# A change to a kernel

A Trainium2 kernel in raw Bass for eight cores. Each change is traced through the code before it is run; then its result is given, and at the end why.

## The inputs

From the reference program:

~~~python
kernel_name = 'mk_cond_resid_d2_seqx_r8_f7ff6c'
~~~

The reference program's inputs, by name, type and shape, before any split over the cores:

~~~text
x: float32 [128, 32, 512]
itok_B_78_3631: int32 [128]
itok_B_2_6: int32 [128]
L0_cond_log_dt: float32 [32]
L0_cond_C: float32 [32, 64, 2]
L0_cond_log_A_real: float32 [32, 64]
L0_cond_A_imag: float32 [32, 64]
L0_cond_D: float32 [32]
L1_cond_W_gate: float32 [1376, 512]
L1_cond_W_up: float32 [1376, 512]
L1_cond_W_down: float32 [512, 1376]
L1_cond_A_gate: float32 [1, 16, 16, 512]
L1_cond_B_gate: float32 [1, 16, 1376, 16]
L1_cond_A_up: float32 [1, 16, 16, 512]
L1_cond_B_up: float32 [1, 16, 1376, 16]
L1_cond_A_down: float32 [1, 16, 16, 1376]
L1_cond_B_down: float32 [1, 16, 512, 16]
~~~

## The kernel

This version passes the check below. Parts that the changes do not touch are left out, as marked.

~~~python
from contextlib import ExitStack
import concourse.bass as bass
from concourse import mybir
F32 = mybir.dt.float32
F16 = mybir.dt.float16
I32 = mybir.dt.int32
ALU = mybir.AluOpType
ACT = mybir.ActivationFunctionType
P = 128
CORES = 8
NB_ALL, NH, NL = 128, 32, 512
NB = NB_ALL // CORES
TOK = NB * NH
NST = 64
FF = 1376
R = 16
NAD = 16
KL = NL // P
FT = (FF + P - 1) // P
# ... lines 20 to 27 stand in the diff
KZ = 2 * CHUNK + NL
STRIP = KZ - CHUNK
# ... lines 30 to 35 stand in the diff
O_SCALE = S_ACT * S_W
assert S_T * S_W == 0.5 * G_SCALE and S_T2 * S_W == 0.5 * O_SCALE
TWO_PI = 6.283185307179586
# ... lines 39 to 42 left out
TURN = 6.283185
# ... lines 44 to 47 left out
EXP_C = [0.00139411, 0.00836917, 0.04166635, 0.16666505, 0.5, 1.0]
WP = 2 * KL * P
WD0 = 2 * KL * FF
# ... lines 51 to 57 stand in the diff
assert sorted(ORDER) == list(range(len(PIECES))) and len(SPLIT_AT) == FT
C_PAR, C_D = 0, 5 * NH
C_LAG = C_D + NH
C_LPOS = C_LAG + NE
C_TMASK = C_LPOS + XCOL
C_HPI = C_TMASK + GT
# ... lines 64 to 68 left out
N_SMALL = C_ID + P
# ... lines 70 to 72 left out
NEARLY = 3
BANKS = ((0, 1), (2, 3), (6, 7), (5, 4))
WARM = (28, 22)
AHEAD = 8
DOWN_BANK = (4, 0, 1, 2, 3)
def build(nc, small, ints, xr, xa, wall, a_tab, b_tab, ad_tab, bd_tab, out):
    ctx = ExitStack()
    with ctx:
        def sb(name, shape, dt):
            return ctx.enter_context(nc.sbuf_tensor(name, shape, dt))
        def sem(name):
            return ctx.enter_context(nc.semaphore(name))
        kd = nc.dram_tensor("kd", [NHG * 2, KZ * HG], F16, kind="Internal").ap()
        small_sb = sb("small_sb", [P, N_SMALL], F32)
        ints_sb = sb("ints_sb", [P, N_INT], I32)
        idx = sb("idx", [P, NIDX], I32)
# ... lines 89 to 108 stand in the diff
        XR = NH * 4 * NB * 2
        xr_hl = early[:, 0:2 * XR].rearrange("p (e h n) -> p e h n", e=2, h=NH)
        xr_h, xr_l = xr_hl[:, 0], xr_hl[:, 1]
        strips2 = early[:, 2 * XR:2 * XR + 2 * HG * STRIP].rearrange("p (s n h) -> p s n h", s=2, h=HG)
        strips_late = ad_hl[:].rearrange("p q m e b r -> p (q m e b r)")[:, 0:HG * STRIP]
        strips = [strips2[:, 0], strips2[:, 1], strips_late.rearrange("p (n h) -> p n h", h=HG), strips2[:, 0]]
        act = early[:, 0:2 * FT * TOK].rearrange("p (m e n) -> p m e n", m=FT, e=2)
# ... lines 116 to 141 stand in the diff
            c0[0] += n
            assert c0[0] <= 62 * NH
            return chain[:, c0[0] - n:c0[0]]
# ... lines 145 to 149 left out
        lpos = small_sb[:, C_LPOS:C_TMASK]
# ... lines 151 to 166 left out
        def term(x4, o, i):
            return x4[:, (2 * o + i) * NH:(2 * o + i + 1) * NH]
        ps = ctx.enter_context(nc.psum_tensor("ps", [P, 8, 512], F32))
        K_BANK = (0, 1, 2, 3)
        Y_BANK = (4, 5, 6, 4)
# ... lines 172 to 178 stand in the diff
        s_xa = [sem(f"x_in{g}") for g in range(NHG)]
        s_xr = [sem(f"xr_in{i}") for i in range(NHG)]
        s_w = [sem(f"w_in{i}") for i in range(NRAW)]
        s_gb = [sem(f"b_in{i}") for i in range(2)]
        s_idx, s_zero, s_issued = sem("idx_ready"), sem("zeros_ready"), sem("gather_issued")
        s_v, s_a = sem("vector_step"), sem("trig_ready")
        s_mag, s_exp = sem("decay_exponents_ready"), sem("decays_ready")
        s_theta, s_fac2 = sem("angles_ready"), sem("second_factors_ready")
        s_k, s_kh, s_kl = [sem(n) for n in ("kernels_summed", "kernel_high", "kernel_low")]
        s_kz = sem("kernel_zeros_stored")
        s_kw = [sem(f"kernel_stored{i}") for i in range(NHG)]
        s_strip = [sem(f"strips_in{i}") for i in range(NHG)]
        s_xrh, s_xrs, s_xrc = [sem(n) for n in ("xr_high", "xr_scaled", "xr_copied")]
        s_xrl, s_xrd = sem("xr_low"), sem("last_xr_low")
        s_y, s_ym, s_x1, s_xh, s_xl = [sem(n) for n in ("conv_done", "conv_masked", "x1_ready", "x1_high", "x1_low")]
# ... lines 194 to 211 stand in the diff
            n = PIECES[ORDER[i]][1]
            return wraw[:, i % NRAW, 0:n]
        def split_views(i):
# ... lines 215 to 220 left out
            return ORDER.index(piece) + 1
        def turned_a(i, half):
# ... lines 223 to 234 stand in the diff
        def strip_load(eng, g, e):
            src = bass.AP(kd.tensor, (g * 2 + e) * KZ * HG, [[HG, CHUNK], [1, STRIP * HG]])
            eng.dma_start(strips[g][e * CHUNK:(e + 1) * CHUNK].rearrange("p n h -> p (n h)"),
# ... lines 238 to 241 left out
        def _(dve):
            v = nc.vector
            at = V
            def op(name, ins):
                at[name] = len(at) + 1
                ins.then_inc(s_v, 1)
            def after(name):
                dve.wait_ge(s_v, at[name])
            def bc(x, m):
                return x.unsqueeze(2).to_broadcast([x.shape[0], x.shape[1], m])
            stt, ts, tt = v.scalar_tensor_tensor, v.tensor_scalar, v.tensor_tensor
            between = [
# ... lines 254 to 256 left out
                ("c10", lambda: ts(term(c4, 1, 0), c_b, -2.0, None, ALU.mult)),
                ("a_im2", lambda: tt(u3, a_im, a_im, ALU.mult)),
# ... lines 259 to 269 stand in the diff
                    if name == "c00":
                        dve.wait_ge(s_small, 16 * N_SMALL_DMA)
                    if name in needs:
# ... lines 273 to 412 left out
            def xr_copy(q):
                if q < NHG - 1:
                    dve.wait_ge(s_xrl, q + 1)
                else:
                    dve.wait_ge(s_xrd, 1)
                heads = slice(q * HG, (q + 1) * HG)
                v.tensor_copy(xr_hl[CHUNK:P, :, heads].rearrange("p e h n -> p e (h n)"),
                              xr_hl[0:CHUNK, :, heads].rearrange("p e h n -> p e (h n)")).then_inc(s_xrc, 1)
            def xr_low(q):
                dve.wait_ge(s_xrh, q + 1)
                heads = slice(q * HG, (q + 1) * HG)
                v.scalar_tensor_tensor(xr_l[0:CHUNK, heads].rearrange("p h n -> p (h n)"),
                                       xr_raw[:, q * XR // NHG:(q + 1) * XR // NHG], S_X,
                                       xr_h[0:CHUNK, heads].rearrange("p h n -> p (h n)"),
                                       ALU.mult, ALU.subtract).then_inc(s_xrd, 1)
# ... lines 428 to 438 left out
            xr_copy(1)
            def w_low(i):
# ... lines 441 to 457 stand in the diff
                    v.scalar_tensor_tensor(a_part(1, i, half), turned_a(i, half), S_W, a_part(0, i, half), ALU.mult,
# ... lines 459 to 522 stand in the diff
                v.scalar_tensor_tensor(bd_hl[:, 1], bd_raw, S_W, bd_hl[:, 0], ALU.mult, ALU.subtract).then_inc(s_bdl, 1)
            done = EARLY
            for m in range(FT):
                rows = slice(0, fsize(m))
# ... lines 527 to 530 left out
                v.scalar_tensor_tensor(af[rows, m % 2], ps[rows, BANKS[m % len(BANKS)][1], :], S_ACT / G_SCALE,
                                       sg[rows, m % 2], ALU.mult, ALU.mult).then_inc(s_af, 1)
                dve.wait_ge(s_acth, m + 1)
                v.tensor_tensor(act[rows, m, 1], af[rows, m % 2], act[rows, m, 0], ALU.subtract).then_inc(s_actl, 1)
                for _ in SPLIT_AT[m]:
                    w_low(done)
                    done += 1
                if m == 8:
# ... lines 539 to 553 stand in the diff
        @block.scalar
        def _(act_e):
            s = nc.scalar
            def xr_high(q):
                raw = xr_raw[:, q * XR // NHG:(q + 1) * XR // NHG]
                act_e.wait_ge(s_xr[q], 16)
                s.activation(xr_h[0:CHUNK, q * HG:(q + 1) * HG].rearrange("p h n -> p (h n)"), raw, ACT.Copy,
                             scale=S_X).then_inc(s_xrh, 1)
            def xr_scaled(q):
                raw = xr_raw[:, q * XR // NHG:(q + 1) * XR // NHG]
                act_e.wait_ge(s_xrh, q + 1)
                s.activation(raw, raw, ACT.Copy, scale=S_X).then_inc(s_xrs, 1)
            def w_high(i):
                hi, _ = split_views(i)
                p = ORDER[i]
                act_e.wait_ge(s_w[i % NRAW], 16 * (i // NRAW + 1))
# ... lines 570 to 576 stand in the diff
                s.activation(sin_t[i][:, :, FAC1], theta[i][:, :, FAC1], ACT.Sin, scale=-TURN).then_inc(s_a, 1)
                s.activation(sin_t[i][:, :, FAC2], theta[i][:, :, FAC2], ACT.Sin, bias=bias2,
                             scale=-TURN).then_inc(s_a, 1)
                act_e.wait_ge(s_v, V[f"size{i}"])
                s.activation(cos_t[i], turns[i][:, :, FAC1], ACT.Sin, bias=half_pi, scale=-TURN).then_inc(s_a, 1)
            def decays(i):
                act_e.wait_ge(s_mag, i + 1)
                s.activation(mag[i], mag[i], ACT.Exp).then_inc(s_exp, 1)
            def kernel_high(i):
                act_e.wait_ge(s_k, i + 1)
# ... lines 587 to 593 stand in the diff
            act_e.wait_ge(s_v, V["turn_step"])
            s.activation(sin1, th1, ACT.Sin, scale=-TURN).then_inc(s_a, 1)
            s.activation(cos1, ab1, ACT.Sin, bias=half_pi, scale=-TURN).then_inc(s_a, 1)
# ... lines 597 to 603 stand in the diff
            xr_high(2)
            sines(2)
            kernel_high(1)
            sines(3)
            act_e.wait_ge(s_kl, 2)
# ... lines 609 to 613 left out
            act_e.wait_ge(s_kl, 3)
            kernel_store(s, 2)
            kernel_high(3)
# ... lines 617 to 654 stand in the diff
                act_e.wait_ge(s_gu, m + 1)
                if m >= 2:
                    act_e.wait_ge(s_af, m - 1)
                s.activation(sg[rows, m % 2], ps[rows, BANKS[m % len(BANKS)][0], :], ACT.Silu,
                             scale=1 / G_SCALE).then_inc(s_sg, 1)
                act_e.wait_ge(s_af, m + 1)
                s.activation(act[rows, m, 0], af[rows, m % 2], ACT.Copy).then_inc(s_acth, 1)
# ... lines 662 to 664 left out
                if m == 4:
                    act_e.wait_ge(s_gad, 16 * NB)
                    for q in range(NGRP):
                        raw = ad_raw[:, q * G4:(q + 1) * G4]
                        s.activation(ad_hl[:, q, :, 0].rearrange("p m b r -> p b m r"),
                                     raw.rearrange("p b (m r) -> p b m r", r=R), ACT.Copy,
                                     scale=S_W).then_inc(s_adh, 1)
                        act_e.wait_ge(s_adh, q + 1)
                        s.activation(raw, raw, ACT.Copy, scale=S_W).then_inc(s_ads, 1)
                if m == 8:
                    act_e.wait_ge(s_gbd, 16 * NGRP)
# ... lines 676 to 682 stand in the diff
            def kernel_sum(i):
                pe.wait_ge(s_v, V[f"factors{i}"])
                pe.wait_ge(s_fac2, i + 1)
                for h in range(HG):
                    mm(ps[0:CA, K_BANK[i], h:HG * CC:HG], g1[i][:, h, :], fac2[i][:, h, :],
                       start=(h == 0), stop=False, skip_group_check=True)
                mm(ps[0:CA, K_BANK[i], 0:HG], onehot, d_row[:, i * HG:(i + 1) * HG],
# ... lines 690 to 696 stand in the diff
            def conv(g, heads=range(HG)):
                pe.wait_ge(s_xrc, g + 1)
                if g == 2:
                    pe.wait_ge(s_al, 2)
                if g == 3:
                    pe.wait_ge(s_x1, 1)
                pe.wait_ge(s_strip[g], 32)
                for hh in heads:
                    h = g * HG + hh
                    for o in range(-1, 2 * KL - 1):
# ... lines 707 to 719 stand in the diff
                f = fsize(m)
                pe.wait_ge(s_wl, split_count(m))
                if m >= len(BANKS):
                    pe.wait_ge(s_af, m - len(BANKS) + 1)
                for g in halves:
                    if BANKS[m % len(BANKS)][g] == T_BANK:
                        pe.wait_ge(s_tf, 1)
                    o = ps[0:f, BANKS[m % len(BANKS)][g], :]
# ... lines 728 to 734 stand in the diff
            def early_gate_up(m, hg):
                heads = slice(hg * HG, (hg + 1) * HG)
# ... lines 737 to 762 stand in the diff
                if i == 0:
                    pe.wait_ge(s_small, 16 * N_SMALL_DMA)
                else:
                    pe.wait_ge(s_kl, 2)
                for c in range(2 * KL):
                    k, g = c // 2, c % 2
                    bank = ps[:, A_BANK[i] + k // 2, :].rearrange("p (k q g n) -> p k q g n", k=2, q=2, g=2)
                    last = mm(bank[:, k % 2, :, g],
                              a_rows[:, i, g * NL + k * P:g * NL + (k + 1) * P], eye,
                              start=(c % 4 == 0), stop=(c % 4 == 3), skip_group_check=True)
                last.then_inc(s_at, 1)
# ... lines 774 to 789 left out
            pe.wait_ge(s_xl, NHG)
            for q in range(NGRP):
                for k in range(KL):
# ... lines 793 to 813 stand in the diff
                lora_up(m)
            def lora_down_in(m):
                kf = fsize(m)
                for q in range(NGRP):
# ... lines 818 to 839 stand in the diff
            for m in range(AHEAD):
                pe.wait_ge(s_actl, m + 1)
                lora_down_in(m)
            for k in range(2):
                pe.wait_ge(s_af, DOWN_AFTER[k] + 1)
                for m in range(AHEAD):
                    if k == 0:
                        pe.wait_ge(s_wl, split_count(FT + m * NL // WP))
                    down(k, m)
            for m in range(AHEAD, FT):
                pe.wait_ge(s_actl, m + 1)
                lora_down_in(m)
                pe.wait_ge(s_wl, split_count(FT + m * NL // WP))
# ... lines 853 to 857 left out
            pe.wait_ge(s_t2l, 1)
# ... lines 859 to 865 left out
        def _(sp):
            sp.dma_start(small_sb[:, C_PAR:C_D], small[:, C_PAR:C_D]).then_inc(s_par, 16)
            sp.dma_start(small_sb[:, C_D:], small[:, C_D:]).then_inc(s_small, 16)
            sp.dma_start(ints_sb[:], ints).then_inc(s_small, 16)
            def w_load(i):
                c, n = PIECES[ORDER[i]]
                if i >= NRAW:
                    sp.wait_ge(s_wl, i - NRAW + 1)
                sp.dma_start(raw_view(i), wall[:, c:c + n]).then_inc(s_w[i % NRAW], 16)
            for q in range(NHG):
                n = XR // NHG
                sp.dma_start(xr_raw[:, q * n:(q + 1) * n], xr[:, q * n:(q + 1) * n]).then_inc(s_xr[q], 16)
            sp.wait_ge(s_zero, 2)
            sp.dma_start(kd[:, 0:(P - 1) * HG], kd_zeros).then_inc(s_kz, 16)
# ... lines 880 to 891 stand in the diff
                strip_load(sp, i, 0)
                strip_load(sp, i, 1)
            x_load(2)
            sp.wait_ge(s_kw[NHG - 1], 16)
# ... lines 896 to 929 stand in the diff
            sp.wait_ge(s_out, 16 * (KL + 1))
        @block.gpsimd
        def _(pool):
# ... lines 933 to 938 stand in the diff
            g.tensor_scalar(idx[:, NB:], adp[:, NB:], float(R), None, ALU.mult).then_inc(s_idx, 1)
            pool.wait_ge(s_idx, 2)
            g.tensor_tensor(idx[:], idx[:], base, ALU.add).then_inc(s_idx, 1)
            pool.wait_ge(s_idx, 3)
            gathers = [0]
            def gather(dst, tab, j, s):
                gathers[0] += 1
                g.indirect_dma_start(out=dst, out_offset=None, in_=tab,
                                     in_offset=bass.IndirectOffsetOnAxis(ap=idx[:, j:j + 1], axis=0),
                                     engine_sem=s_issued).then_inc(s, 16)
            def gathers_issued():
                pool.wait_ge(s_issued, gathers[0])
# ... lines 951 to 953 left out
            def exponents(i):
                g.tensor_tensor(mag[i], d_re[:, i * HG:(i + 1) * HG].unsqueeze(2).to_broadcast([P, HG, NE]),
                                lags.unsqueeze(1).to_broadcast([P, HG, NE]), ALU.mult).then_inc(s_mag, 1)
# ... lines 957 to 971 left out
            def xr_low(q):
# ... lines 973 to 975 left out
                g.tensor_tensor(xr_l[0:CHUNK, q * HG:(q + 1) * HG].rearrange("p h n -> p (h n)"), raw,
                                xr_h[0:CHUNK, q * HG:(q + 1) * HG].rearrange("p h n -> p (h n)"),
                                ALU.subtract).then_inc(s_xrl, 1)
# ... lines 979 to 982 left out
            second_factor(1)
            xr_low(1)
# ... lines 985 to 1005 stand in the diff
    import numpy as np
    import concourse.bacc as bacc
# ... lines 1008 to 1019 left out
    b_tab = np.concatenate([arr(b)[0].transpose(0, 2, 1).reshape(NAD * R, FF) for b in (L1_cond_B_gate, L1_cond_B_up)],
                           axis=1)
# ... lines 1022 to 1024 left out
    bd_tab = arr(L1_cond_B_down)[0].transpose(0, 2, 1).reshape(NAD * R, NL)
    c = arr(L0_cond_C)
    small = np.zeros((P, N_SMALL), np.float32)
    par = [np.broadcast_to(arr(L0_cond_log_dt), (NST, NH)), arr(L0_cond_log_A_real).T, arr(L0_cond_A_imag).T]
    for i, rows in enumerate((slice(0, NST), slice(NST, P))):
        small[rows, C_PAR:C_D] = np.concatenate(par + [c[:, :, i].T, c[:, :, 1 - i].T], axis=1)
    small[:, C_D:C_LAG] = arr(L0_cond_D)
# ... lines 1032 to 1038 stand in the diff
    small[:NST, C_QUARTER] = 0.25
    small[:, C_ONE] = 1.0
    small[:, C_ID:] = np.eye(P)
# ... lines 1042 to 1046 left out
    for core in range(CORES):
        mine = slice(core * NB, (core + 1) * NB)
        xb, ad = arr(x)[mine], adapter[mine]
        ints = np.zeros((P, N_INT), np.int32)
        ints[:, 0:NB] = length[mine]
        ints[:, NB:2 * NB] = ad
        ints[:, 2 * NB:2 * NB + 2] = ad.reshape(2, 8).T[rows // R]
# ... lines 1054 to 1060 stand in the diff
    nc = bacc.Bacc("TRN2", target_bir_lowering=False, num_devices=CORES)
    aps = {k: nc.dram_tensor(k, v.shape, mybir.dt.from_np(v.dtype), kind="ExternalInput").ap()
           for k, v in in_maps[0].items()}
# ... lines 1064 to 1067 stand in the diff
~~~

## The check

Each version is built for the chip and then run in the instruction-level simulator with its race detector on. The run must end, and the outputs must be finite and agree with the reference within bounds. A version can fail by a data race, a semaphore race, a deadlock, NaN or inf, wrong values, a read of memory that it has not written, or a refusal by the build. The simulator fills memory that was never written with NaN and refuses most reads of bytes that still belong to an earlier tile.

## Change 1, to the kernel above

~~~diff
--- before.py
+++ after.py
@@ -20,8 +20,6 @@
 G4 = 4
 NGRP = NB // G4
 GT = G4 * NH
-NPAIR = NB // 2
-PT = 2 * NH
 CA, CC = 16, 32
 NE = CA + CC
 CHUNK = 64
@@ -30,6 +28,9 @@
 HG = 8
 NHG = NH // HG
 XCOL = KL * NB
+A_RAW = 2 * 2 * NL
+N_TAB = NH * (5 * NE + 2 * CA) + A_RAW
+assert N_TAB >= NGRP * (FF + NL) + NB * (FF + P - 1) // P * R
 S_K, S_X, S_W, S_T, S_ACT, S_T2 = 256.0, 8.0, 256.0, 4.0, 4.0, 2.0
 G_SCALE = S_X * S_W
 Y_SCALE = S_K * S_X
@@ -51,7 +52,7 @@
 NW = WD0 + FT * NL
 PIECES = [(m * WP, min(WP, WD0 - m * WP)) for m in range(FT)]
 PIECES += [(c, min(WP, NW - c)) for c in range(WD0, NW, WP)]
-NRAW, NGU = 3, 4
+NRAW, NGU = 5, 4
 EARLY = 5
 SPLIT_AT = [[5], [6], [7], [8], [9], [10, 11], [12], [13], [14, 15], [16], []]
 ORDER = list(range(EARLY)) + [i for s in SPLIT_AT for i in s]
@@ -89,20 +90,19 @@
         wgu = sb("wgu", [P, NGU, 2, WP], F16)
         wd = sb("wd", [P, 2, FT * NL], F16)
         wraw = sb("wraw", [P, NRAW, WP], F32)
-        x1 = sb("x1", [P, NH, KL, NB], F32)
-        xs = sb("xs", [P, 2, KL, NB, NH], F16)
+        x1 = sb("x1", [P, NHG, KL, HG, NB], F32)
+        xs = sb("xs", [P, 2, KL, NH, NB], F16)
         a_hl = sb("a_hl", [P, 2, KL, NGRP, 2, G4, R], F16)
         ad_hl = sb("ad_hl", [P, NGRP, FT, 2, G4, R], F16)
-        bp = sb("bp", [P, NPAIR, 2, FF], F16)
+        tables = sb("tables", [P, N_TAB], F32)
         early = sb("early", [P, 2 * NH * 2 * 4 * NB + HG * 2 * STRIP], F16)
-        stage = sb("stage", [P, 2 * 2 * 2 * FF], F16)
-        mask = sb("mask", [P, XCOL], F32)
+        xr_raw = sb("xr_raw", [CHUNK, NH * 4 * NB * 2], F32)
+        mask = sb("mask", [P, KL, HG, NB], F32)
         lenf = sb("lenf", [P, NB], F32)
         tf = sb("tf", [P, NGRP, GT], F32)
-        th = sb("th", [P, NGRP, GT], F16)
-        tl = sb("tl", [P, NGRP, GT], F16)
-        tm = sb("tm", [P, 2, NPAIR, PT], F16)
-        zrow = sb("zrow", [P, 2, P], F16)
+        t_h = sb("t_h", [P, 2, NGRP, GT], F16)
+        t_l = sb("t_l", [P, 2, NGRP, GT], F16)
+        zrow = sb("zrow", [P, P], F16)
         khl = sb("khl", [CA, NHG, 2, CC, HG], F16)
         warm = sb("warm", [NH, 2], F32)
         chain = sb("chain", [P, 62 * NH], F32)
@@ -116,26 +116,24 @@
         o1 = 2 * FT * TOK
         sg = early[:, o1:o1 + 4 * TOK].bitcast(F32).rearrange("p (s n) -> p s n", s=2)
         kd_zeros = tf[0:2 * NHG].rearrange("p q n -> p (q n)").bitcast(F16)[:, 0:(P - 1) * HG]
-        xr_raw = stage[0:CHUNK, 0:2 * XR].bitcast(F32)
-        b_dense = stage[:, :].rearrange("p (s e f) -> p s e f", s=2, e=2)
-        ad_raw = stage[:, 0:2 * NB * FT * R].bitcast(F32).rearrange("p (b n) -> p b n", b=NB)
-        bd_raw = stage[:, 0:2 * NGRP * NL].bitcast(F32).rearrange("p (q n) -> p q n", q=NGRP)
+        bp = tables[:, 0:NGRP * FF].bitcast(F16).rearrange("p (q g f) -> p q g f", q=NGRP, g=2)
+        ad_raw = tables[:, NGRP * FF:NGRP * FF + NB * FT * R].rearrange("p (b n) -> p b n", b=NB)
+        bd_raw = tables[:, NGRP * FF + NB * FT * R:NGRP * (FF + NL) + NB * FT * R].rearrange("p (q n) -> p q n", q=NGRP)
+        th, tl = t_h[:, 0], t_h[:, 1]
         b_raw = [wd[:, e, 0:4 * FF].bitcast(F32) for e in range(2)]
         bd_hl = a_hl[:].rearrange("p e k q g b r -> p (e k q g b r)").rearrange("p (e q n) -> p e q n", e=2, q=NGRP)
-        out_sb = xs[:].rearrange("p e k b h -> p (e k b h)").bitcast(F32)
+        out_sb = xs[:].rearrange("p e k h b -> p (e k h b)").bitcast(F32)
         af = early[:, o1 + 4 * TOK:o1 + 8 * TOK].bitcast(F32).rearrange("p (s n) -> p s n", s=2) \
             if o1 + 8 * TOK <= 2 * XR + 2 * HG * STRIP else sb("af", [P, 2, TOK], F32)
-        kt = bp[:].rearrange("p j g f -> p (j g f)").bitcast(F32)
         kt0 = [0]
-        A_RAW = 2 * 2 * NL
         def table(n):
             kt0[0] += HG * n
-            assert kt0[0] <= NPAIR * FF - A_RAW
-            return kt[:, kt0[0] - HG * n:kt0[0]].rearrange("p (h n) -> p h n", h=HG)
+            assert kt0[0] <= N_TAB - A_RAW
+            return tables[:, kt0[0] - HG * n:kt0[0]].rearrange("p (h n) -> p h n", h=HG)
         theta, turns, sin_t, mag = [[table(NE) for _ in range(NHG)] for _ in range(4)]
         cos_t, g1, g2 = [[table(CA) for _ in range(NHG)] for _ in range(3)]
         fac2 = [table(CC) for _ in range(NHG)]
-        a_rows = kt[:, NPAIR * FF - A_RAW:].rearrange("p (i n) -> p i n", i=2)
+        a_rows = tables[:, N_TAB - A_RAW:].rearrange("p (i n) -> p i n", i=2)
         FAC1, FAC2 = slice(0, CA), slice(CA, NE)
         c0 = [0]
         def col(n=NH):
@@ -172,7 +170,7 @@
         A_BANK = (6, 0)
         DOWN_AFTER = [max(m for m in range(FT) if DOWN_BANK[k] in BANKS[m % len(BANKS)]) for k in range(2)]
         T_BANK, T2_BANK = 4, 5
-        HALVES = (range(NGRP // 2), range(NGRP // 2, NGRP))
+        HALVES = (slice(0, NHG // 2), slice(NHG // 2, NHG))
         T2_AFTER = max(m for m in range(FT) if T2_BANK in BANKS[m % len(BANKS)])
         s_par, s_small, s_gad, s_gbd = [sem(n) for n in ("parameters_in", "small_in", "ad_in", "bd_in")]
         s_ga = [sem(f"a_in{i}") for i in range(2)]
@@ -194,18 +192,15 @@
         s_wh, s_wl = sem("w_high"), sem("w_low")
         s_at, s_ah, s_al = [sem(n) for n in ("a_turned", "a_high", "a_low")]
         s_bh, s_bl = sem("b_high"), sem("b_low")
-        s_pkl = sem("b_low_paired")
-        s_pk = [sem(f"b_paired{i}") for i in range(2)]
         s_adh, s_ads, s_adl = [sem(n) for n in ("ad_high", "ad_scaled", "ad_low")]
         s_bdh, s_bdl = sem("bd_high"), sem("bd_low")
-        s_ta, s_tf, s_th, s_tl, s_tm = [sem(n) for n in ("t_summed", "t_masked", "t_high", "t_low", "t_paired")]
+        s_ta, s_tf, s_th, s_tl = [sem(n) for n in ("t_summed", "t_masked", "t_high", "t_low")]
         s_wu = sem("gate_up_weights_used")
         s_gu, s_sg, s_af = [sem(n) for n in ("gate_up_done", "silu_done", "gated_done")]
         s_acth, s_actl = sem("act_high"), sem("act_low")
         s_t2, s_t2f, s_t2h, s_t2l = [sem(n) for n in ("t2_summed", "t2_masked", "t2_high", "t2_low")]
         s_d, s_o, s_out = [sem(n) for n in ("down_done", "out_ready", "out_stored")]
         N_SMALL_DMA = 2
-        B_PACKS = (3 * 4, 2 * 4)
         def fsize(m):
             return min(P, FF - m * P)
         def raw_view(i):
@@ -223,12 +218,16 @@
             return ps[:, A_BANK[i] + half, :].rearrange("p (k n) -> p k n", k=2)
         def a_part(e, i, half):
             return a_hl[:, e, 2 * half:2 * half + 2, 2 * i:2 * i + 2].rearrange("p k q g b r -> p k (q g b r)")
-        def late_pair(blk, jq):
-            return (blk * 4 + jq + 1) * 2 * FF > 2 * (NPAIR * FF - A_RAW)
         def group_x1(g):
-            return x1[:, g * HG:(g + 1) * HG].rearrange("p h k b -> p (h k b)")
-        def group_xs(g, e, k):
-            return xs[:, e, k, :, g * HG:(g + 1) * HG].rearrange("p b h -> p h b")
+            return x1[:, g].rearrange("p k h b -> p k (h b)")
+        def group_xs(g, e):
+            return xs[:, e, :, g * HG:(g + 1) * HG].rearrange("p k h b -> p k (h b)")
+        def tokens(x):
+            return x.rearrange("p (h b) -> p h b", b=NB)
+        def adapters(x, q):
+            return tokens(x)[:, :, q * G4:(q + 1) * G4]
+        def b_rows(q):
+            return slice(CHUNK * (q % 2), CHUNK * (q % 2) + CHUNK)
         def kernel_store(eng, i):
             dst = bass.AP(kd.tensor, (i * 2 * KZ + P - 1) * HG, [[CC * HG, CA], [KZ * HG, 2], [1, CC * HG]])
             eng.dma_start(dst, khl[:, i].rearrange("a e c h -> a e (c h)")).then_inc(s_kw[i], 16)
@@ -259,11 +258,8 @@
                 ("c00", lambda: ts(term(c4, 0, 0), c_a, sign2, None, ALU.mult)),
                 ("lenf", lambda: v.tensor_copy(lenf[:], ints_sb[:, 0:NB])),
                 ("c11", lambda: ts(term(c4, 1, 1), term(c4, 0, 0), -1.0, None, ALU.mult)),
-                ("mask", lambda: tt(mask[:].rearrange("p (k b) -> p k b", k=KL),
-                                    lenf[:].unsqueeze(1).to_broadcast([P, KL, NB]),
-                                    lpos.rearrange("p (k b) -> p k b", k=KL), ALU.is_gt)),
             ]
-            needs = {"c11": "c00", "mask": "lenf"}
+            needs = {"c11": "c00"}
             def fill():
                 if between:
                     name, emit = between.pop(0)
@@ -441,17 +437,13 @@
                 hi, lo = split_views(i)
                 dve.wait_ge(s_wh, i + 1)
                 v.scalar_tensor_tensor(lo, raw_view(i), S_W, hi, ALU.mult, ALU.subtract).then_inc(s_wl, 1)
-            def b_low(i, half):
+            def b_low(q, half):
+                r = b_rows(q)
+                o = b_rows(q + 1)
                 cols = slice(half * FF, (half + 1) * FF)
-                dve.wait_ge(s_bh, i + 1)
-                v.scalar_tensor_tensor(b_dense[:, i, 1, cols], b_raw[i][:, cols], S_W, b_dense[:, i, 0, cols],
-                                       ALU.mult, ALU.subtract).then_inc(s_bl, 1)
-            def pair_b_low(jq):
-                dve.wait_ge(s_bl, 4)
-                if late_pair(1, jq):
-                    dve.wait_ge(s_at, 2)
-                v.tensor_copy(bp[64:96, 4 + jq].rearrange("p g f -> p (g f)"),
-                              b_dense[32 * jq:32 * jq + 32, 1, 1, :]).then_inc(s_pkl, 1)
+                dve.wait_ge(s_bh, q + 1)
+                v.scalar_tensor_tensor(bp[o, q, half], b_raw[q // 2][r, cols], S_W, bp[r, q, half], ALU.mult,
+                                       ALU.subtract).then_inc(s_bl, 1)
             def a_low(i):
                 for half in range(2):
                     dve.wait_ge(s_ah, 2 * i + half + 1)
@@ -459,64 +451,62 @@
                                            ALU.subtract).then_inc(s_al, 1)
             def conv_add(g):
                 ym = tf[:].rearrange("p q n -> p (q n)")
-                ym_h = ym.rearrange("p (h n) -> p h n", h=HG)
-                mask_h = mask[:].unsqueeze(1).to_broadcast([P, HG, XCOL])
                 dve.wait_ge(s_y, g + 1)
                 if g:
                     dve.wait_ge(s_x1, g)
-                v.scalar_tensor_tensor(ym_h, ps[:, Y_BANK[g], :].rearrange("p (h n) -> p h n", h=HG), 1 / Y_SCALE,
-                                       mask_h, ALU.mult, ALU.mult).then_inc(s_ym, 1)
+                v.scalar_tensor_tensor(ym, ps[:, Y_BANK[g], :], 1 / Y_SCALE, mask[:].rearrange("p k h b -> p (k h b)"),
+                                       ALU.mult, ALU.mult).then_inc(s_ym, 1)
                 dve.wait_ge(s_ym, g + 1)
                 dve.wait_ge(s_xa[g], 16)
-                v.tensor_tensor(group_x1(g), group_x1(g), ym, ALU.add).then_inc(s_x1, 1)
+                flat = x1[:, g].rearrange("p k h b -> p (k h b)")
+                v.tensor_tensor(flat, flat, ym, ALU.add).then_inc(s_x1, 1)
             def x1_low(g):
                 dve.wait_ge(s_xh, g + 1)
-                for k in range(KL):
-                    last = v.scalar_tensor_tensor(group_xs(g, 1, k), x1[:, g * HG:(g + 1) * HG, k, :], S_X,
-                                                  group_xs(g, 0, k), ALU.mult, ALU.subtract)
-                last.then_inc(s_xl, 1)
+                v.scalar_tensor_tensor(group_xs(g, 1), group_x1(g), S_X, group_xs(g, 0), ALU.mult,
+                                       ALU.subtract).then_inc(s_xl, 1)
             w_low(0)
             kernel_low(3)
             xr_low(3)
             a_low(0)
+            op("mask", tt(mask[:], lenf[:].unsqueeze(1).unsqueeze(1).to_broadcast([P, KL, HG, NB]),
+                          lpos.rearrange("p (k b) -> p k b", k=KL).unsqueeze(2).to_broadcast([P, KL, HG, NB]),
+                          ALU.is_gt))
+            after("mask")
             conv_add(0)
             xr_copy(2)
             a_low(1)
             x1_low(0)
             w_low(1)
+            xr_copy(3)
             conv_add(1)
-            xr_copy(3)
+            b_low(0, 0)
             x1_low(1)
-            b_low(0, 0)
+            b_low(0, 1)
+            b_low(1, 0)
             conv_add(2)
-            b_low(0, 1)
+            b_low(1, 1)
             x1_low(2)
             w_low(2)
             conv_add(3)
-            b_low(1, 0)
+            b_low(2, 0)
             x1_low(3)
-            b_low(1, 1)
+            b_low(2, 1)
             w_low(3)
-            for jq in range(2):
-                pair_b_low(jq)
+            b_low(3, 0)
             def masked(bank, scale, ready, done):
                 dve.wait_ge(ready, 1)
                 v.scalar_tensor_tensor(tf[:], ps[:, bank, :].rearrange("p (q n) -> p q n", q=NGRP), scale,
                                        tmask.unsqueeze(1).to_broadcast([P, NGRP, GT]), ALU.mult,
                                        ALU.mult).then_inc(done, 1)
             masked(T_BANK, S_T / G_SCALE, s_ta, s_tf)
-            pair_b_low(2)
-            dve.wait_ge(s_th, 1)
-            def t_rows(r0, t):
-                for i in range(4):
-                    g, ph = i // 2, i % 2
-                    v.tensor_copy(tm[r0:r0 + 32, g].rearrange("p (q h) c -> p q h c", h=2)[:, :, ph, :],
-                                  t[32 * i:32 * i + 32, :, PT * ph:PT * ph + PT]).then_inc(s_tm, 1)
-            v.tensor_tensor(tl[:], tf[:], th[:], ALU.subtract).then_inc(s_tl, 1)
-            t_rows(64, th)
-            dve.wait_ge(s_tl, 1)
-            t_rows(32, tl)
-            pair_b_low(3)
+            for g in range(2):
+                rows = slice(CHUNK * g, CHUNK * g + CHUNK)
+                dve.wait_ge(s_th, g + 1)
+                dve.wait_ge(s_zero, 3)
+                for odd in range(2):
+                    v.tensor_tensor(t_l[b_rows(odd), g, odd::2], tf[rows, odd::2], t_h[rows, g, odd::2],
+                                    ALU.subtract).then_inc(s_tl, 1)
+            b_low(3, 1)
             w_low(EARLY - 1)
             def bd_low():
                 dve.wait_ge(s_bdh, 1)
@@ -539,15 +529,16 @@
                     bd_low()
             masked(T2_BANK, S_T2 / O_SCALE, s_t2, s_t2f)
             dve.wait_ge(s_t2h, 1)
-            v.tensor_tensor(tl[:], tf[:], th[:], ALU.subtract).then_inc(s_t2l, 1)
+            v.tensor_tensor(tl, tf[:], th, ALU.subtract).then_inc(s_t2l, 1)
             def result(k, groups, bank):
-                b = slice(groups[0] * G4, (groups[-1] + 1) * G4)
-                v.scalar_tensor_tensor(out_sb[:, k * TOK:(k + 1) * TOK].rearrange("p (b h) -> p b h", b=NB)[:, b],
-                                       ps[:, bank, :].rearrange("p (b h) -> p b h", b=NB)[:, b], 1 / O_SCALE,
-                                       x1[:, :, k, b].rearrange("p h b -> p b h"), ALU.mult, ALU.add).then_inc(s_o, 1)
+                cols = slice(groups.start * HG * NB, groups.stop * HG * NB)
+                v.scalar_tensor_tensor(out_sb[:, k * TOK:(k + 1) * TOK][:, cols].rearrange("p (g n) -> p g n", n=HG * NB),
+                                       ps[:, bank, cols].rearrange("p (g n) -> p g n", n=HG * NB), 1 / O_SCALE,
+                                       x1[:, groups, k].rearrange("p g h b -> p g (h b)"), ALU.mult,
+                                       ALU.add).then_inc(s_o, 1)
             for k in range(KL - 1):
                 dve.wait_ge(s_d, k + 1)
-                result(k, range(NGRP), DOWN_BANK[k])
+                result(k, slice(0, NHG), DOWN_BANK[k])
             for i, groups in enumerate(HALVES):
                 dve.wait_ge(s_d, KL + i)
                 result(KL - 1, groups, DOWN_BANK[KL - 1 + i])
@@ -570,7 +561,7 @@
                 if NGU <= p < FT:
                     act_e.wait_ge(s_wu, p - NGU + 1)
                 if p == FT:
-                    act_e.wait_ge(s_bl, 4)
+                    act_e.wait_ge(s_bl, 2 * NGRP)
                 s.activation(hi, raw_view(i), ACT.Copy, scale=S_W).then_inc(s_wh, 1)
             def sines(i):
                 act_e.wait_ge(s_v, V[f"turn{i}"])
@@ -587,7 +578,7 @@
                 s.activation(khl[:, i, 0].rearrange("a c h -> a (c h)"), ps[0:CA, K_BANK[i], 0:HG * CC], ACT.Copy,
                              scale=S_K).then_inc(s_kh, 1)
             act_e.wait_ge(s_zero, 1)
-            s.activation(warm[:, 0:1], zrow[0:NH, 0, 0:1], ACT.Sin)
+            s.activation(warm[:, 0:1], zrow[0:NH, 0:1], ACT.Sin)
             xr_high(0)
             xr_scaled(0)
             xr_high(1)
@@ -597,7 +588,7 @@
             sines(0)
             for i in range(NHG):
                 decays(i)
-            s.activation(warm[:, 1:2], zrow[0:NH, 0, 0:1], ACT.Sin)
+            s.activation(warm[:, 1:2], zrow[0:NH, 0:1], ACT.Sin)
             kernel_high(0)
             xr_scaled(1)
             sines(1)
@@ -617,38 +608,37 @@
             w_high(1)
             act_e.wait_ge(s_kl, 4)
             kernel_store(s, 3)
-            def b_high(i):
-                act_e.wait_ge(s_gb[i], 16)
-                s.activation(b_dense[:, i, 0], b_raw[i], ACT.Copy, scale=S_W).then_inc(s_bh, 1)
+            def b_high(q):
+                r = b_rows(q)
+                act_e.wait_ge(s_gb[q // 2], 16)
+                s.activation(bp[r, q].rearrange("p g f -> p (g f)"), b_raw[q // 2][r], ACT.Copy,
+                             scale=S_W).then_inc(s_bh, 1)
             def a_high(i):
                 act_e.wait_ge(s_at, i + 1)
                 for half in range(2):
                     s.activation(a_part(0, i, half), turned_a(i, half), ACT.Copy, scale=S_W).then_inc(s_ah, 1)
             def x1_high(g):
                 act_e.wait_ge(s_x1, g + 1)
-                for k in range(KL):
-                    last = s.activation(group_xs(g, 0, k), x1[:, g * HG:(g + 1) * HG, k, :], ACT.Copy, scale=S_X)
-                last.then_inc(s_xh, 1)
+                s.activation(group_xs(g, 0), group_x1(g), ACT.Copy, scale=S_X).then_inc(s_xh, 1)
             for i in range(2):
                 a_high(i)
             x1_high(0)
-            act_e.wait_ge(s_xrl, NHG - 1)
-            act_e.wait_ge(s_xrd, 1)
+            act_e.wait_ge(s_k, NHG)
             b_high(0)
             x1_high(1)
             b_high(1)
             x1_high(2)
             w_high(2)
+            b_high(2)
             x1_high(3)
+            b_high(3)
             w_high(EARLY - 2)
             w_high(EARLY - 1)
             act_e.wait_ge(s_tf, 1)
-            s.activation(th[:], tf[:], ACT.Copy).then_inc(s_th, 1)
-            act_e.wait_ge(s_th, 1)
-            for i in range(4):
-                g, ph = i // 2, i % 2
-                s.activation(tm[0:32, g].rearrange("p (q h) c -> p q h c", h=2)[:, :, ph, :],
-                             th[32 * i:32 * i + 32, :, PT * ph:PT * ph + PT], ACT.Copy).then_inc(s_tm, 1)
+            for other in range(2):
+                for g in range(2):
+                    rows = slice(CHUNK * g, CHUNK * g + CHUNK)
+                    s.activation(t_h[b_rows(g + other), g], tf[rows], ACT.Copy).then_inc(s_th, 1)
             done = EARLY
             for m in range(FT):
                 rows = slice(0, fsize(m))
@@ -676,7 +666,7 @@
                     act_e.wait_ge(s_ta, 1)
                     s.activation(bd_hl[:, 0], bd_raw, ACT.Copy, scale=S_W).then_inc(s_bdh, 1)
             act_e.wait_ge(s_t2f, 1)
-            s.activation(th[:], tf[:], ACT.Copy).then_inc(s_t2h, 1)
+            s.activation(th, tf[:], ACT.Copy).then_inc(s_t2h, 1)
         @block.tensor
         def _(pe):
             mm = nc.tensor.matmul
@@ -690,7 +680,7 @@
                    start=False, stop=True, skip_group_check=True).then_inc(s_k, 1)
             def warm_up(n):
                 for _ in range(n):
-                    mm(ps[:, T2_BANK, 0:P], zrow[:, 0, :], zrow[:, 0, :], start=True, stop=True)
+                    mm(ps[:, T2_BANK, 0:P], zrow[:], zrow[:], start=True, stop=True)
             for i in range(2):
                 kernel_sum(i)
                 warm_up(WARM[i])
@@ -707,13 +697,13 @@
                         k0 = (o + 1) // 2
                         par = o % 2
                         ncol = NB * (KL - k0)
-                        cols = slice(NB * k0, NB * k0 + ncol)
                         t = strips[g][:, CHUNK * (o + 1):CHUNK * (o + 1) + P, hh]
                         xc = slice(par * XCOL, par * XCOL + ncol)
                         first, final = o == -1, o == 2 * KL - 2
-                        y = ps[:, Y_BANK[g], :].rearrange("p (h n) -> p h n", h=HG)[:, hh, cols]
-                        mm(y, t, xr_h[:, h, xc], start=first, stop=False, skip_group_check=True)
-                        last = mm(y, t, xr_l[:, h, xc], start=False, stop=final, skip_group_check=True)
+                        y = ps[:, Y_BANK[g], :].rearrange("p (k h b) -> p k h b", k=KL, h=HG)[:, k0:, hh, :]
+                        mm(y, t, xr_h[:, h, xc].rearrange("p (k b) -> p k b", b=NB), start=first, stop=False, skip_group_check=True)
+                        last = mm(y, t, xr_l[:, h, xc].rearrange("p (k b) -> p k b", b=NB), start=False, stop=final,
+                                  skip_group_check=True)
                 if hh == HG - 1:
                     last.then_inc(s_y, 1)
             def gate_up(m, halves=range(2), passes=PASSES):
@@ -728,7 +718,7 @@
                     for we, xe in passes:
                         for k in range(KL):
                             c = (g * KL + k) * f
-                            last = mm(o, wgu[:, m % NGU, we, c:c + f], xs[:, xe, k].rearrange("p b h -> p (b h)"),
+                            last = mm(o, wgu[:, m % NGU, we, c:c + f], xs[:, xe, k].rearrange("p h b -> p (h b)"),
                                       start=(k == 0 and we == 0 and xe == 0), stop=False)
                 if 1 in halves and PASSES[-1] in passes:
                     last.then_inc(s_wu, 1)
@@ -737,26 +727,26 @@
                 pe.wait_ge(s_wl, split_count(m))
                 pe.wait_ge(s_xl, hg + 1)
                 for g in range(2):
-                    o = ps[:, BANKS[m][g], :].rearrange("p (b h) -> p b h", b=NB)[:, :, heads]
+                    o = ps[:, BANKS[m][g], heads.start * NB:heads.stop * NB]
                     for we, xe in PASSES:
                         for k in range(KL):
                             c = (g * KL + k) * P
-                            last = mm(o, wgu[:, m, we, c:c + P], xs[:, xe, k, :, heads],
+                            last = mm(o, wgu[:, m, we, c:c + P], xs[:, xe, k, heads].rearrange("p h b -> p (h b)"),
                                       start=(hg == 0 and k == 0 and we == 0 and xe == 0), stop=False,
                                       skip_group_check=True)
                 if hg == NHG - 1:
                     last.then_inc(s_wu, 1)
-            def pairs_ready(blk):
-                pe.wait_ge(s_pk[blk], 16 * B_PACKS[blk])
-                if blk:
-                    pe.wait_ge(s_pkl, 4)
-            def lora_up(m, pairs=range(NPAIR)):
+            def b_ready(end):
+                pe.wait_ge(s_bl, 2 * end)
+            def lora_up(m, groups=range(NGRP)):
                 f = fsize(m)
                 for g in range(2):
-                    for j in pairs:
-                        last = mm(ps[0:f, BANKS[m % len(BANKS)][g], j * PT:(j + 1) * PT], bp[0:96, j, g, m * P:m * P + f],
-                                  tm[0:96, g, j, :], start=False, stop=(j == NPAIR - 1), skip_group_check=(m < NEARLY))
-                if NPAIR - 1 in pairs:
+                    for q in groups:
+                        o = adapters(ps[0:f, BANKS[m % len(BANKS)][g], :], q)
+                        for t in (t_h, t_l):
+                            last = mm(o, bp[:, q, g, m * P:m * P + f], t[:, g, q].rearrange("p (h b) -> p h b", b=G4),
+                                      start=False, stop=(t is t_l and q == NGRP - 1), skip_group_check=(m < NEARLY))
+                if NGRP - 1 in groups:
                     last.then_inc(s_gu, 1)
             def turn_a(i):
                 pe.wait_ge(s_ga[i], 16)
@@ -793,21 +783,22 @@
                     for ae, xe in PASSES:
                         last = mm(ps[:, T_BANK, q * GT:(q + 1) * GT],
                                   a_hl[:, ae, k, q].rearrange("p g b r -> p (g b r)"),
-                                  xs[:, xe, k, q * G4:(q + 1) * G4, :].rearrange("p b h -> p (b h)"),
+                                  xs[:, xe, k, :, q * G4:(q + 1) * G4],
                                   start=(k == 0 and ae == 0 and xe == 0), stop=(k == KL - 1 and xe == 1))
             last.then_inc(s_ta, 1)
             early_gate_up(2, 3)
             gate_up(NEARLY, range(1))
-            pe.wait_ge(s_tm, 12)
-            pairs_ready(0)
+            pe.wait_ge(s_th, 4)
+            pe.wait_ge(s_tl, 4)
+            b_ready(2)
             for m in range(NEARLY):
-                lora_up(m, range(NPAIR // 2))
+                lora_up(m, range(2))
             gate_up(NEARLY, range(1, 2), PASSES[:-1])
-            pairs_ready(1)
-            lora_up(0, range(NPAIR // 2, NPAIR))
+            b_ready(NGRP)
+            lora_up(0, range(2, NGRP))
             gate_up(NEARLY, range(1, 2), PASSES[-1:])
             for m in range(1, NEARLY):
-                lora_up(m, range(NPAIR // 2, NPAIR))
+                lora_up(m, range(2, NGRP))
             lora_up(NEARLY)
             for m in range(NEARLY + 1, FT):
                 gate_up(m)
@@ -818,22 +809,25 @@
                     cols = slice(q * GT, (q + 1) * GT)
                     for e in range(2):
                         last = mm(ps[:, T2_BANK, cols], ad_hl[0:kf, q, m].rearrange("p e b r -> p (e b r)"),
-                                  act[0:kf, m, e, cols], start=(m == 0 and q == 0 and e == 0),
+                                  adapters(act[0:kf, m, e], q), start=(m == 0 and q == 0 and e == 0),
                                   stop=(m == FT - 1 and q == NGRP - 1 and e == 1), skip_group_check=True)
                 if m == FT - 1:
                     last.then_inc(s_t2, 1)
-            def down(k, m, groups=range(NGRP), bank=None):
+            def down(k, m, groups=slice(0, NHG), bank=None):
                 kf = fsize(m)
                 w = slice(m * NL + k * P, m * NL + (k + 1) * P)
-                cols = slice(groups[0] * GT, (groups[-1] + 1) * GT)
+                cols = slice(groups.start * HG * NB, groups.stop * HG * NB)
                 for we, ae in PASSES:
                     mm(ps[:, bank or DOWN_BANK[k], cols], wd[0:kf, we, w], act[0:kf, m, ae, cols],
                        start=(m == 0 and we == 0 and ae == 0), stop=False)
-            def lora_down_out(k, groups=range(NGRP), bank=None):
-                for q in groups:
+            def lora_down_out(k, groups=slice(0, NHG), bank=None):
+                heads = slice(groups.start * HG, groups.stop * HG)
+                for q in range(NGRP):
+                    o = adapters(ps[:, bank or DOWN_BANK[k], :], q)[:, heads]
                     for be, t in ((0, th), (0, tl), (1, th)):
-                        last = mm(ps[:, bank or DOWN_BANK[k], q * GT:(q + 1) * GT], bd_hl[:, be, q, k * P:(k + 1) * P],
-                                  t[:, q, :], start=False, stop=(be == 1 and q == groups[-1]))
+                        last = mm(o, bd_hl[:, be, q, k * P:(k + 1) * P],
+                                  t[:, q].rearrange("p (h b) -> p h b", b=G4)[:, heads], start=False,
+                                  stop=(be == 1 and q == NGRP - 1))
                 last.then_inc(s_d, 1)
             pe.wait_ge(s_adl, NGRP)
             pe.wait_ge(s_af, T2_AFTER + 1)
@@ -880,12 +874,14 @@
             w_load(0)
             def x_load(g):
                 n = HG * XCOL
-                sp.dma_start(group_x1(g), xa[:, g * n:(g + 1) * n]).then_inc(s_xa[g], 16)
+                sp.dma_start(x1[:, g].rearrange("p k h b -> p (k h b)"),
+                             xa[:, g * n:(g + 1) * n]).then_inc(s_xa[g], 16)
             for g in range(2):
                 x_load(g)
             sp.wait_ge(s_kl, 1)
             kernel_store(sp, 0)
             w_load(1)
+            w_load(2)
             sp.wait_ge(s_kz, 16)
             for i in range(NHG - 1):
                 sp.wait_ge(s_kw[i], 16)
@@ -896,34 +892,16 @@
             sp.wait_ge(s_y, 1)
             for e in range(2):
                 strip_load(sp, NHG - 1, e)
-            w_load(2)
             x_load(3)
-            def pair_b(blk, jq, copies):
-                if late_pair(blk, jq):
-                    sp.wait_ge(s_at, 2)
-                rows = slice(32 * jq, 32 * jq + 32)
-                for r0, e in copies:
-                    sp.dma_start(bp[r0:r0 + 32, blk * 4 + jq].rearrange("p g f -> p (g f)"),
-                                 b_dense[rows, blk, e, :]).then_inc(s_pk[blk], 16)
-            high, low = ((0, 0), (32, 0)), ((64, 1),)
-            sp.wait_ge(s_k, NHG)
             w_load(3)
-            sp.wait_ge(s_bh, 2)
-            for jq in range(4):
-                pair_b(0, jq, high)
             w_load(4)
-            sp.wait_ge(s_bl, 2)
-            for jq in range(4):
-                pair_b(0, jq, low)
-            for jq in range(4):
-                pair_b(1, jq, high)
             for i in range(EARLY, len(PIECES)):
                 w_load(i)
             for k in range(KL - 1):
                 sp.wait_ge(s_o, k + 1)
                 sp.dma_start(out[k], out_sb[:, k * TOK:(k + 1) * TOK]).then_inc(s_out, 16)
             for i, groups in enumerate(HALVES):
-                cols = slice(groups[0] * GT, (groups[-1] + 1) * GT)
+                cols = slice(groups.start * HG * NB, groups.stop * HG * NB)
                 sp.wait_ge(s_o, KL + i)
                 sp.dma_start(out[KL - 1, :, cols],
                              out_sb[:, (KL - 1) * TOK:KL * TOK][:, cols]).then_inc(s_out, 16)
@@ -933,6 +911,7 @@
             g = nc.gpsimd
             g.memset(zrow[:], 0.0).then_inc(s_zero, 1)
             g.memset(kd_zeros, 0.0).then_inc(s_zero, 1)
+            g.memset(t_l[:], 0.0).then_inc(s_zero, 1)
             pool.wait_ge(s_small, 16 * N_SMALL_DMA)
             adp, base = ints_sb[:, NB:NB + NIDX], ints_sb[:, NB + NIDX:]
             g.tensor_scalar(idx[:, 0:NB], adp[:, 0:NB], float(P), None, ALU.mult).then_inc(s_idx, 1)
@@ -985,21 +964,18 @@
             second_factor(2)
             second_factor(3)
             xr_low(2)
-            for i in range(2):
-                pool.wait_ge(s_pk[i], 16 * B_PACKS[i])
-            pool.wait_ge(s_pkl, 4)
+            pool.wait_ge(s_xl, NHG)
+            pool.wait_ge(s_at, 2)
             for b in range(NB):
                 gather(ad_raw[:, b], ad_tab, b, s_gad)
+            for q in range(NGRP):
+                gather(bd_raw[:, q], bd_tab, NB + 2 + q, s_gbd)
             gathers_issued()
             for q in range(NGRP):
                 pool.wait_ge(s_ads, q + 1)
                 g.tensor_tensor(ad_hl[:, q, :, 1].rearrange("p m b r -> p b m r"),
                                 ad_raw[:, q * G4:(q + 1) * G4].rearrange("p b (m r) -> p b m r", r=R),
                                 ad_hl[:, q, :, 0].rearrange("p m b r -> p b m r"), ALU.subtract).then_inc(s_adl, 1)
-            pool.wait_ge(s_adl, NGRP)
-            for q in range(NGRP):
-                gather(bd_raw[:, q], bd_tab, NB + 2 + q, s_gbd)
-            gathers_issued()
 def kernel(x, itok_B_78_3631, itok_B_2_6, L0_cond_log_dt, L0_cond_C, L0_cond_log_A_real, L0_cond_A_imag, L0_cond_D,
            L1_cond_W_gate, L1_cond_W_up, L1_cond_W_down, L1_cond_A_gate, L1_cond_B_gate, L1_cond_A_up,
            L1_cond_B_up, L1_cond_A_down, L1_cond_B_down):
@@ -1032,7 +1008,7 @@
     rows = np.arange(P)
     small[:, C_LAG:C_LPOS] = np.concatenate([CC * np.arange(CA), np.arange(CC)])
     small[:, C_LPOS:C_TMASK] = (rows[:, None] + P * np.arange(KL)).repeat(NB, axis=1)
-    small[:, C_TMASK:C_HPI] = (rows % CHUNK // R)[:, None] == np.arange(GT) // NH
+    small[:, C_TMASK:C_HPI] = (rows % CHUNK // R)[:, None] == np.arange(GT) % G4
     small[:, C_HPI] = TWO_PI / 4
     small[:NST, C_BIAS2] = TWO_PI / 4
     small[:, C_SIGN] = np.where(rows < NST, 2.0, -2.0)
@@ -1054,7 +1030,7 @@
         ints[:, 2 * NB + 2:NB + NIDX] = ad.reshape(NGRP, G4).T[rows % CHUNK // R]
         ints[:, NB + NIDX:] = base
         xr = xb.reshape(NB, NH, KL, 2, CHUNK)[..., ::-1].transpose(4, 1, 3, 2, 0).reshape(CHUNK, -1)
-        xa = xb.reshape(NB, NH, KL, P).transpose(3, 1, 2, 0).reshape(P, -1)
+        xa = xb.reshape(NB, NHG, HG, KL, P).transpose(4, 1, 3, 2, 0).reshape(P, -1)
         arrays = {"small": small, "ints": ints, "xr": xr, "xa": xa, "wall": wall, "a_tab": a_tab,
                   "b_tab": b_tab, "ad_tab": ad_tab, "bd_tab": bd_tab}
         in_maps.append({k: np.ascontiguousarray(v) for k, v in arrays.items()})
@@ -1064,4 +1040,4 @@
     y = nc.dram_tensor("y", (KL, P, TOK), F32, kind="ExternalOutput").ap()
     build(nc, out=y, **aps)
     r = run_bass_kernel_spmd(nc, in_maps, core_ids=list(range(CORES)))
-    return np.concatenate([r.results[i]["y"].reshape(NL, NB, NH).transpose(1, 2, 0) for i in range(CORES)], axis=0)
+    return np.concatenate([r.results[i]["y"].reshape(NL, NH, NB).transpose(2, 1, 0) for i in range(CORES)], axis=0)
~~~

### Trace

1. Hunks in diff order.
- Constants: `NPAIR`, `PT` go; `A_RAW`, `N_TAB` come; `NRAW` 3 to 5.
- Buffers: x1, xs, mask get head-major layouts; `tables` replaces bp; xr_raw gets its own bytes; stage, tm go; t_h, t_l come; zrow halves.
- Views: bp, ad_raw, bd_raw, a_rows and the decay tables lie in `tables`. `HALVES` become head-group slices.
- Semaphores: s_pk, s_pkl, s_tm go.
- Vector: mask moves later, b_low works by group, t_l replaces tm, and `result` changes.
- Scalar: b_high by group, x1_high in one instruction, four t_h copies.
- Tensor: conv, early_gate_up, lora_up, t sums, down and lora_down_out get new column orders.
- Sync: pair copies go, w_load(2) is earlier. Pool: third memset, new waits, bd gathers follow the ad gathers.
- Host: tmask, xa, result transpose.

2. Is there room? In bytes: small 565 columns (if lines 64 to 68 hold five single-column constants) 2260, ints 240, idx 88, wgu 16384, wd 22528, wraw 20480, x1 8192, xs 8192, a_hl 8192, ad_hl 11264, tables 43008, early 34816, xr_raw 16384, mask 2048, lenf 64, tf 2048, t_h and t_l 4096, zrow 256, khl 4096, warm 8, chain 7936. The sum is 212580, about 212640 with 32-byte padding. The Trainium skill's SBUF page gives 224 KiB less 16 KiB, about 208 KiB. `af` stays inside early: 11264 + 4096 = 15360 <= 17408. It fits narrowly; an allocation in a left-out line cannot be seen.

3. Tables: 4·1536 + 3·512 + 1024 = 8704 = N_TAB - A_RAW, so `assert kt0[0] <= N_TAB - A_RAW` holds. The other assert gives 7552 + 187·16 = 10544 <= 10752. bp is 0..5504, ad_raw 5504..8320, bd_raw 8320..10368, a_rows 8704..10752.

4. Can b_high overwrite live tables? bp covers theta, turns, sin and part of mag. `act_e.wait_ge(s_k, NHG)` follows four kernel sums, each behind `V[f"factors{i}"]` and s_fac2, so every reader has finished. Closed for bp. ad_raw also covers cos, g1, g2 and fac2. Pool's `wait_ge(s_xl, NHG)` follows conv(3), hence all kernel sums. bd_raw over a_rows is closed by `pool.wait_ge(s_at, 2)`. ad_raw and bd_raw are disjoint, so the dropped s_adl wait guarded nothing that remains.

5. Mask. It reads lenf [P,1,1,16] broadcast and lpos [P,4,1,16] broadcast, output [P,4,8,16]: three free dimensions, as in the ad_hl operands that the kernel already uses. Is lenf complete? Its increment on s_v precedes later chain entries that `after` waits for; those call sites are partly left out. `after("mask")` closes mask to conv_add(0). Being the last printed entry of V, it shifts no earlier count.

6. Conv: for o = -1, k0 = 0, output 4×16 and moving columns 64..127; for o = 6, k0 = 3, 16 columns from 0. Shapes agree. Each head's start clears the bank's bits only after the previous head has finished, so no sum is lost. The bank order (k h b) equals mask, tf and `x1[:, g]`, and xa's transpose(4,1,3,2,0) gives g, k, h, b.

7. B rows. Gathered block i has partition p on sample 8i + p//16, so group q sits at b_rows(q): q=0 on 0..63 of block 0, q=1 on 64..127, q=3 on 64..127 of block 1. High goes to the same rows, low to the other half. Inputs of b_low share a start partition. All 128 rows of every q are written.

8. t. The A stationary gives partition 64g + 16b + r and columns (h b) with b of 4, matching `np.arange(GT) % G4`. The four t_h copies put th of g in both halves: g=0 on 0..63, g=1 on 64..127, then swapped. s_th of 1 and 2 are exactly the copies whose rows the subtraction reads. t_l gets the residual on b_rows(odd) only; the other half is zero from the memset, ordered by `dve.wait_ge(s_zero, 3)`. So bp·t_h = (Bh+Bl)·th and bp·t_l = Bh·tl. s_tl reaches 2·2 = 4, s_th 4: both PE waits match.

9. s_bl: two per group, 8 in all. b_ready(2) needs 4 and is met by b_low(1,1). b_ready(4) needs 8, met by b_low(3,1), which awaits no later PE work. w_high at p == FT waits for 8, after DVE has passed its early part.

10. Cycles? ACT runs x1_high(0), b_high(0), x1_high(1), b_high(1), x1_high(2), w_high(2), b_high(2), x1_high(3), b_high(3), w_high(3). DVE runs conv_add(1), b_low(0,0), x1_low(1), b_low(0,1), b_low(1,0), conv_add(2), b_low(1,1), x1_low(2), w_low(2), conv_add(3), b_low(2,0). Each wait of b_low, x1_low and w_low names an ACT step whose own s_x1 was already given. No cycle appears.

11. wraw: w_load(5) waits for s_wl >= 1 and reuses slot 0; w_load(16) waits for 12, slot 1. `16 * (i // NRAW + 1)` follows NRAW.

12. PSUM. early_gate_up writes 128 contiguous columns per hg, start only at hg 0; later groups find clear bits and overwrite. Bank 0/1 reuse stays behind x1_low(0), still after a_low(1). lora_up outputs [f,32,4], moving [128,32,4], four disjoint column sets accumulating on set bits. The PE order in 774 to 789 is left out but unchanged.

13. Second t: PE reads of t_h and t_l precede s_t2, so overwriting th and tl after s_t2f is ordered. tf too: PE waited for all four copies.

14. Down: cols = groups·128 over (h b). lora_down_out takes [heads, 4] on both sides; for half 1, heads 16..31 and columns 256..511. x1[:, groups, k] gives (g, h b). Host reshape(NL, NH, NB).transpose(2,1,0) restores the batch. Hidden callers receive slices from HALVES; only printed signatures can be checked.

15. Weighing: no fault was met. The riskiest new access is the gather into `tables` over a_rows and fac2, closed by `pool.wait_ge(s_at, 2)` and the s_xl wait. The remaining doubt is the SBUF total, narrowly under the limit. The forecast is a pass.

Verdict before the run: it passes the check (chance of passing: 81 in 100).

### Result

The version passed the check.

## Why change 1 passed

A near version failed with a data race:

~~~text
PsumBankConflict: PSUM bank conflict (core 0): PE WRITE(ps) and the earlier PE WRITE(ps) both use PSUM bank 0, partitions 0-31, and nothing orders them: the earlier instruction is PE instruction #964 and engine PE is only synchronized with PE instructions through #926. PSUM collision: two Tensor Engine matmuls from different row tiles (stationary operands at SBUF partitions 0 and 64, tiling mode 64x128) write the same PSUM bank quadrant (partitions 0-127 and 0-127) without ordering. The PE array runs different row tiles of one tiling mode concurrently; on trn2 this is NRT error 1004 (PSUM_COLLISION) at 4 or more fp32 columns per matmul and silently wrong sums at 1-2 columns.
[cut]
~~~

From that version to this one:

~~~diff
--- before.py
+++ after.py
@@ -503,4 +503,5 @@
                 rows = slice(CHUNK * g, CHUNK * g + CHUNK)
                 dve.wait_ge(s_th, g + 1)
+                dve.wait_ge(s_zero, 3)
                 for odd in range(2):
                     v.tensor_tensor(t_l[b_rows(odd), g, odd::2], tf[rows, odd::2], t_h[rows, g, odd::2],
@@ -743,9 +744,7 @@
                     for q in groups:
                         o = adapters(ps[0:f, BANKS[m % len(BANKS)][g], :], q)
-                        r = b_rows(q)
-                        mm(o, bp[:, q, g, m * P:m * P + f], t_h[:, g, q].rearrange("p (h b) -> p h b", b=G4),
-                           start=False, stop=False, skip_group_check=True)
-                        last = mm(o, bp[r, q, g, m * P:m * P + f], t_l[r, g, q].rearrange("p (h b) -> p h b", b=G4),
-                                  start=False, stop=(q == NGRP - 1), skip_group_check=True)
+                        for t in (t_h, t_l):
+                            last = mm(o, bp[:, q, g, m * P:m * P + f], t[:, g, q].rearrange("p (h b) -> p h b", b=G4),
+                                      start=False, stop=(t is t_l and q == NGRP - 1), skip_group_check=(m < NEARLY))
                 if NGRP - 1 in groups:
                     last.then_inc(s_gu, 1)
@@ -913,4 +912,5 @@
             g.memset(zrow[:], 0.0).then_inc(s_zero, 1)
             g.memset(kd_zeros, 0.0).then_inc(s_zero, 1)
+            g.memset(t_l[:], 0.0).then_inc(s_zero, 1)
             pool.wait_ge(s_small, 16 * N_SMALL_DMA)
             adp, base = ints_sb[:, NB:NB + NIDX], ints_sb[:, NB + NIDX:]
~~~

The easiest place to break was the low-part matmul of `lora_up`. The residual t for group q is nonzero only on `b_rows(q)`: partitions 0 to 63 for even q, 64 to 127 for odd q.

The near version used just those rows, `bp[r, q, g, ...]` with `t_l[r, g, q]`. Its stationary operands therefore started at partition 0 or 64, and all groups of one m and g wrote the same bank. The message names exactly that: operands at "SBUF partitions 0 and 64, tiling mode 64x128", bank 0. The pair is likely two such low matmuls of neighbouring groups. The rule, from the message and the PSUM skill page, is that different row tiles of one tiling mode must not write one bank quadrant unordered.

This version runs `for t in (t_h, t_l)` over `bp[:, q, g, ...]`, all 128 rows, so `lora_up` has no second row tile. The unused half of `t_l` must then be zero, because the same rows of bp hold the low part of B. `g.memset(t_l[:], 0.0)` supplies the zeros. `dve.wait_ge(s_zero, 3)` orders them before the residual writes, and `pe.wait_ge(s_tl, 4)` orders those before the matmuls. Without the memset and its wait the full-height read would meet unwritten bytes (not run).

On the chip, whether the full-height `t_h` matmul between the two low ones would have separated them is not shown.

The trace in hindsight. The forecast was right. Step 8 decided it for values: it saw the zero half of `t_l` and the line `dve.wait_ge(s_zero, 3)`. Neither step 8 nor step 12 asked which row tile each stationary operand uses, so the reason for the full-height operand was missed. Step 15 named the gather into `tables` as riskiest instead. The table bounds and the semaphore totals 4, 4 and 8 recount correctly. The result settles the space doubt of step 2 for this build. Step 2 assumed five columns in left-out lines, step 5 rested on unprinted `after` calls, step 12 on unprinted PE order, and step 14 on hidden callers.

To carry over. When matmuls into one PSUM bank are given stationary operands on different partition halves, check whether they become row tiles of one tiling mode; if full-height operands replace them, check that the padding rows are zeroed and ordered before the read.
